# A change to a kernel

A Trainium2 kernel in Tile for eight cores. Each change is traced through the code before it is run; then its result is given, and at the end why.

## The inputs

From the reference program:

~~~python
kernel_name = 'mk_conv_preact_d1_conv_nchw768_a461b6'
_drawn_inputs = setup_float32
def setup_float32(seed: int = 0):
    np.random.seed(seed)
    _w = jnp.asarray
    def _rec_inputs():
        import jax
        import jax.numpy as jnp
        _gk = jax.random.key(0)
        x = -0.0001538 + 1 * jax.random.normal(jax.random.fold_in(_gk, 1), (8, 768, 32, 32), jnp.float32)
        return x
    x = _rec_inputs()
    def _L0_conv_setup():
        import jax, jax.numpy as jnp
        import numpy as np
        HEADS = 12
        key = jax.random.key(0)
        ks = jax.random.split(key, 5)
        B, C, H, W = (8, 768, 32, 32)
        s = 1.0 / np.sqrt(C)
        x = jax.random.normal(ks[0], (B, C, H, W), dtype=jnp.float32)
        Wq = jax.random.normal(ks[1], (C, C), dtype=jnp.float32) * s
        Wk = jax.random.normal(ks[2], (C, C), dtype=jnp.float32) * s
        Wv = jax.random.normal(ks[3], (C, C), dtype=jnp.float32) * s
        Wp = jax.random.normal(ks[4], (C, C), dtype=jnp.float32) * s
        return {'x': x, 'Wq': Wq, 'Wk': Wk, 'Wv': Wv, 'Wp': Wp}
    _L0_conv_all = _L0_conv_setup()
    _L0_conv_in = {k: v for k, v in _L0_conv_all.items() if k in ('Wq', 'Wk', 'Wv', 'Wp', )}
    del _L0_conv_all
    return {
        "x": x,
        "L0_conv_Wq": _L0_conv_in["Wq"],
        "L0_conv_Wk": _L0_conv_in["Wk"],
        "L0_conv_Wv": _L0_conv_in["Wv"],
        "L0_conv_Wp": _L0_conv_in["Wp"],
    }
def setup_float32(seed=0):
    import zlib
    import numpy as np
    out = dict(_drawn_inputs(seed))
    spreads = {}
    factors = {}
    for name, (base, spread) in spreads.items():
        noise = np.random.default_rng([zlib.crc32(name.encode()), seed]).standard_normal(out[name].shape)
        drawn = base * np.exp(spread * noise) if base else spread * noise
        out[name] = jnp.asarray(drawn.astype(out[name].dtype))
    for name, factor in factors.items():
        out[name] = (out[name] * factor).astype(out[name].dtype)
    return out
def setup_inputs():
    return {k: jnp.asarray(v).astype(jnp.bfloat16) for k, v in setup_float32(0).items()}
~~~

## The kernel

This version passes the check below.

~~~python
import ml_dtypes
import numpy as np
import concourse.bass as bass
import concourse.tile as tile
from concourse import mybir
from concourse.kernels.custom_comms.operand import get_peer_info
from concourse.libnrt import PhysicalAddress
from concourse.replica_groups import logical_to_physical_core_id
BF = mybir.dt.bfloat16
F32 = mybir.dt.float32
AF = mybir.ActivationFunctionType
ALU = mybir.AluOpType
ENG = mybir.EngineType
CHUNKS = [(0, 768), (768, 256)]
JP = 2
def input_shard_spec():
    return {"x": (("core_a", "core_b", "hbm"), None, None, None)}
def kernel(tc, ins, outs):
    nc = tc.nc
    xd = ins["x"].rearrange("o (p j) h w -> p (o j) (h w)", j=6)
    outd = outs[0].rearrange("b (p j) h w -> p b j (h w)", j=6)
    wd = {k: ins["L0_conv_W" + k] for k in "qkvp"}
    ident_d = nc.inline_tensor(np.eye(128).astype(ml_dtypes.bfloat16), name="ident_c")
    grp = np.kron(np.eye(32), np.full((4, 4), 1.0 / 24)).astype(np.float32)
    grp_d = nc.inline_tensor(grp, name="grp_c")
    from contextlib import ExitStack
    es = ExitStack()
    pers = es.enter_context(tc.sbuf_pool(name="pers", bufs=1))
    psS = es.enter_context(tc.psum_pool(name="psS", bufs=2))
    psV = es.enter_context(tc.psum_pool(name="psV", bufs=1))
    psM = es.enter_context(tc.psum_pool(name="psM", bufs=2))
    ptp = es.enter_context(tc.sbuf_pool(name="ptp", bufs=6))
    atp = es.enter_context(tc.sbuf_pool(name="atp", bufs=3))
    early = ExitStack()
    ep = early.enter_context(tc.sbuf_pool(name="early", bufs=1))
    x = pers.tile([128, 6, 1024], BF, name="x")
    ident = pers.tile([128, 128], BF, name="ident")
    G = pers.tile([128, 128], F32, name="G")
    kT = pers.tile([128, 6, 1024], BF, name="kT")
    qT = pers.tile([128, 6, 1024], BF, name="qT")
    V = pers.tile([128, 8, 12, 65], BF, name="V")
    aT = pers.tile([128, 6, 1024], BF, name="aT")
    WpT = pers.tile([128, 6, 768], BF, name="WpT")
    xn = ep.tile([128, 6, 1024], BF, name="xn")
    WT = {k: ep.tile([128, 6, 768], BF, name="WT" + k) for k in "qkv"}
    Wn = {k: ep.tile([128, 24, 192], BF, name="Wn" + k) for k in "kqvp"}
    def load_w(k, c0, c1, eng):
        for P in range(4):
            if k == "p":
                src = wd[k].rearrange("(C k) (ci P i) -> P k C ci i", k=32, P=4, i=32)[P]
                for ci in range(6):
                    eng.dma_start(out=Wn[k][32 * P : 32 * P + 32, c0:c1, 32 * ci : 32 * ci + 32], in_=src[:, c0:c1, ci, :])
            else:
                src = wd[k].rearrange("(C k) (P e) -> P k C e", k=32, P=4)[P]
                eng.dma_start(out=Wn[k][32 * P : 32 * P + 32, c0:c1, :], in_=src[:, c0:c1, :])
    load_w("k", 0, 4, nc.scalar)
    for j in range(6):
        nc.sync.dma_start(out=x[:, j, :], in_=xd[:, j, :])
    load_w("q", 0, 4, nc.scalar)
    nc.sync.dma_start(out=G[:], in_=grp_d[:, :])
    nc.sync.dma_start(out=ident[:], in_=ident_d[:, :])
    load_w("v", 0, 12, nc.sync)
    load_w("k", 4, 24, nc.sync)
    load_w("q", 4, 24, nc.sync)
    load_w("v", 12, 24, nc.sync)
    load_w("p", 0, 24, nc.sync)
    nc.gpsimd.memset(V[:, :, :, 64:65], 1.0)
    epst = pers.tile([128, 1], F32, name="epst")
    nc.gpsimd.memset(epst[:], 1e-5)
    warm = pers.tile([128, 1], F32, name="warm")
    nc.scalar.activation(warm[:], epst[:], AF.Sqrt)
    def wt_unit(k, t):
        def go():
            if k == "p":
                src = Wn[k][:, 4 * t : 4 * t + 4, :].rearrange("p C (j i) -> p j C i", j=6)
                dst = WpT
            else:
                src = Wn[k][:, 4 * t : 4 * t + 4, :].rearrange("p C (i j) -> p j C i", j=6)
                dst = WT[k]
            for j in range(6):
                nc.vector.transpose(dst[:, j, 128 * t : 128 * t + 128], src[:, j])
        return go
    DT, AT = (0, 1, 3, 4), (2, 5)
    st = pers.tile([128, 8, 6], F32, name="st")
    sa = pers.tile([128, 4], F32, name="sa")
    junk = ep.tile([128, 1024], BF, name="junk")
    for i, j in enumerate(DT):
        for h in range(2):
            nc.vector.bn_stats(st[:, 2 * i + h, :], x[:, j, 512 * h : 512 * h + 512])
    for i, j in enumerate(AT):
        nc.scalar.activation(junk[:], x[:, j, :], AF.Copy, accum_out=sa[:, i : i + 1])
        nc.scalar.activation(junk[:], x[:, j, :], AF.Square, accum_out=sa[:, 2 + i : 3 + i])
    mv = pers.tile([128, 2], F32, name="mv")
    nc.vector.bn_aggr(mv[:], st[:])
    m2 = pers.tile([128, 2], F32, name="m2")
    sb = pers.tile([128, 2], F32, name="sb")
    nc.vector.tensor_reduce(sb[:], sa[:].rearrange("p (s i) -> p s i", i=2), axis=mybir.AxisListType.X, op=ALU.add)
    nc.vector.tensor_scalar(sb[:], sb[:], 1.0 / 1024, None, op0=ALU.mult)
    nc.vector.scalar_tensor_tensor(mv[:, 1:2], mv[:, 0:1], mv[:, 0:1], mv[:, 1:2], op0=ALU.mult, op1=ALU.add)
    nc.vector.scalar_tensor_tensor(m2[:], mv[:], 4.0, sb[:], op0=ALU.mult, op1=ALU.add)
    gps = psV.tile([128, 2], F32, name="pv0")
    nc.tensor.matmul(gps[:], G[:], m2[:], start=True, stop=True)
    gs = pers.tile([128, 2], F32, name="gs")
    nc.vector.tensor_copy(gs[:], gps[:])
    nvar = pers.tile([128, 1], F32, name="nvar")
    nc.vector.scalar_tensor_tensor(nvar[:], gs[:, 0:1], gs[:, 0:1], gs[:, 1:2], op0=ALU.mult, op1=ALU.subtract)
    sd = pers.tile([128, 1], F32, name="sd")
    nc.scalar.activation(sd[:], nvar[:], AF.Sqrt, bias=epst[:], scale=-1.0)
    rstd = pers.tile([128, 1], F32, name="rstd")
    nc.vector.reciprocal(rstd[:], sd[:])
    nmr = pers.tile([128, 1], F32, name="nmr")
    nc.vector.scalar_tensor_tensor(nmr[:], gs[:, 0:1], -1.0, rstd[:], op0=ALU.mult, op1=ALU.mult)
    for j in range(6):
        if j in (2, 5):
            nc.scalar.activation(xn[:, j, :], x[:, j, :], AF.Identity, bias=nmr[:], scale=rstd[:])
        else:
            nc.vector.tensor_scalar(xn[:, j, :], x[:, j, :], gs[:, 0:1], rstd[:], op0=ALU.subtract, op1=ALU.mult)
    wt_unit("k", 0)()
    wt_unit("q", 0)()
    def qk_unit(k, dst, pair, n0, w):
        def go():
            pm = psM.tile([128, w], F32, name="mt")
            for j in range(6):
                nc.tensor.matmul(pm[:], WT[k][:, j, pair * 128 : pair * 128 + 128], xn[:, j, n0 : n0 + w], start=j == 0, stop=j == 5)
            nc.vector.tensor_copy(dst[:, pair, n0 : n0 + w], pm[:])
        return go
    def v_unit(half, mt):
        def go():
            pm = psM.tile([128, 6, 64], F32, name="mt")
            for j in range(6):
                nc.tensor.matmul(pm[:], xn[:, j, mt * 128 : mt * 128 + 128], WT["v"][:, j, half * 384 : half * 384 + 384], start=j == 0, stop=j == 5)
            nc.vector.tensor_copy(V[:, mt, half * 6 : half * 6 + 6, 0:64], pm[:])
        return go
    macros = []
    for c, (n0, w) in enumerate(CHUNKS):
        nbs = w // 128
        for pair in range(6):
            blocks = [(mt, nb) for mt in range(8) for nb in range(nbs)]
            slots = [blocks[i : i + 4] for i in range(0, len(blocks), 4)]
            for i in range(0, len(slots), 2):
                macros.append((c, pair, slots[i : i + 2], i == 0, i + 2 >= len(slots)))
    first = {}
    last = {}
    fmt = {}
    for i, (c, pair, sl, _, _) in enumerate(macros):
        for q in sl:
            for mt, nb in q:
                fmt.setdefault((c, pair, mt), i)
    for i, (c, pair, _, _, _) in enumerate(macros):
        first.setdefault((c, pair), i)
        last[(c, pair)] = i
    fillers = []
    def add(dl, ea, cost, fn):
        fillers.append((dl, len(fillers), ea, cost, fn))
    for t in range(3):
        add(0.05, 0, 0, wt_unit("v", t))
    for t in range(3, 6):
        add(first[(0, 3)] - 3, 0, 0, wt_unit("v", t))
    for t in range(1, 6):
        add(first[(0, t)] - 2, 0, 0, wt_unit("k", t))
        add(first[(0, t)] - 2, 0, 0, wt_unit("q", t))
    for mt in range(8):
        add(fmt[(0, 0, mt)] + 1, 0, 1180, v_unit(0, mt))
    for mt in range(8):
        add(fmt[(0, 3, mt)] + 1, 0, 1180, v_unit(1, mt))
    for pair in range(6):
        f = first[(0, pair)]
        if pair:
            add(f, 0, 1580, qk_unit("k", kT, pair, 0, 512))
            add(f, 0, 1580, qk_unit("q", qT, pair, 0, 512))
            add(f, 0, 1580, qk_unit("q", qT, pair, 512, 512))
        add(fmt[(0, pair, 4)], 0, 1580, qk_unit("k", kT, pair, 512, 512))
    fillers = fillers
    late = []
    attn = {}
    def tr_unit(c, pair):
        n0, w = CHUNKS[c]
        nbs = w // 128
        def go():
            pm = psM.tile([128, w], BF, name="mt")
            for nb in range(nbs):
                nc.tensor.transpose(pm[:, nb * 128 : nb * 128 + 128], attn[(c, pair)][:, nb, :], ident[:])
            nc.vector.tensor_copy(aT[:, pair, n0 : n0 + w], pm[:])
        return go
    for c, (n0, w) in enumerate(CHUNKS):
        for pair in range(6):
            e = last[(c, pair)] + 2.5
            add(e + 1, e, 66 * w / 128, tr_unit(c, pair))
    for t in range(6):
        add(first[(1, 0)] - 4 + 0.2 * t, 12, 0, wt_unit("p", t))
    state = {}
    def S_mms(k):
        c, pair, slots, _, _ = macros[k]
        n0, w = CHUNKS[c]
        for si, sl in enumerate(slots):
            sp = psS.tile([128, 2, 512], F32, name="S")
            runs = []
            for i, (mt, nb) in enumerate(sl):
                if runs and runs[-1][0] == mt:
                    runs[-1][3] += 1
                else:
                    runs.append([mt, nb, i, 1])
            for mt, nb, i, cnt in runs:
                for h in range(2):
                    r = slice(64 * h, 64 * h + 64)
                    nc.tensor.matmul(
                        sp[:, h, i * 128 : (i + cnt) * 128],
                        kT[r, pair, mt * 128 : mt * 128 + 128],
                        qT[r, pair, n0 + nb * 128 : n0 + (nb + cnt) * 128],
                        start=True, stop=True,
                    )
            pt = ptp.tile([128, 2, 512], BF, name="PT")
            nc.scalar.activation(pt[:], sp[:], AF.Exp, scale=0.125)
            state[(k, si)] = pt
    pvt = {}
    def PV_mms(k):
        c, pair, slots, isf, isl = macros[k]
        n0, w = CHUNKS[c]
        nbs = w // 128
        if isf:
            pvt[0] = psV.tile([128, nbs, 65], F32, name="pv0")
            pvt[1] = psV.tile([128, nbs, 65], F32, name="pv1")
        for si, sl in enumerate(slots):
            pt = state.pop((k, si))
            for i, (mt, nb) in enumerate(sl):
                for h in range(2):
                    nc.tensor.matmul(
                        pvt[h][:, nb, :],
                        pt[:, h, i * 128 : i * 128 + 128],
                        V[:, mt, 2 * pair + h, :],
                        start=(mt == 0 and nb == 0), stop=(mt == 7 and nb == nbs - 1),
                        skip_group_check=True,
                    )
        if isl:
            at = atp.tile([128, nbs, 128], BF, name="attn")
            for h in range(2):
                rc = atp.tile([128, nbs, 1], F32, name="rc%d" % h)
                nc.vector.reciprocal(rc[:], pvt[h][:, :, 64:65])
                nc.vector.tensor_tensor(at[:, :, 64 * h : 64 * h + 64], pvt[h][:, :, 0:64], rc[:].to_broadcast([128, nbs, 64]), op=ALU.mult)
            attn[(c, pair)] = at
    def run_fillers(k, force=False):
        pass
    opened = {}
    def proj_unit(c, j, n0, w, ot, jj, off):
        def go():
            pm = psM.tile([128, w], F32, name="mt")
            for ci in range(6):
                nc.tensor.matmul(pm[:], WpT[:, ci, j : 768 : 6], aT[:, ci, n0 : n0 + w], start=ci == 0, stop=ci == 5)
            nc.vector.tensor_tensor(ot[:, jj, off : off + w], pm[:], x[:, j, n0 : n0 + w], op=ALU.add)
        return go
    ms = tc.manual_schedule(engines={ENG.PE, ENG.Activation})
    ms.__enter__()
    qk_unit("k", kT, 0, 0, 512)()
    qk_unit("q", qT, 0, 0, 512)()
    qk_unit("q", qT, 0, 512, 512)()
    NM = len(macros)
    order = sorted(fillers)
    total = sum(f[3] for f in order)
    nph1 = first[(1, 0)]
    done_cost = 0.0
    def pump(k, lim, budget):
        used = 0.0
        while order:
            f = None
            for g in order:
                if g[2] <= k:
                    f = g
                    break
            if f is None:
                break
            if f[0] > lim and used >= budget:
                break
            order.remove(f)
            f[4]()
            used += f[3]
        return used
    ph1_cost = sum(f[3] for f in order if f[0] < nph1 + 1)
    for k in range(nph1):
        if k > 0:
            pass
        S_mms(k)
        if k > 0:
            PV_mms(k - 1)
        rem = sum(f[3] for f in order if f[0] < nph1)
        pump(k, k + 1, rem / (nph1 - k))
    pump(nph1, nph1, 0)
    early.close()
    lp = es.enter_context(tc.sbuf_pool(name="late", bufs=1))
    otp = es.enter_context(tc.sbuf_pool(name="otp", bufs=1))
    pieces = []
    for c, (n0, w) in enumerate(CHUNKS):
        for j0 in range(0, 6, JP):
            rv = lp.tile([128, 7, JP * w], BF, name="rv_%d_%d" % (c, j0))
            ot = otp.tile([128, JP, w], BF, name="ot_%d_%d" % (c, j0))
            pieces.append((c, j0, rv, ot))
    def add_proj(c):
        n0, w = CHUNKS[c]
        e = last[(c, 5)] + 3.5
        for c2, j0, rv, ot in pieces:
            if c2 != c:
                continue
            for jj in range(JP):
                for o in range(0, w, 512):
                    ww = min(512, w - o)
                    order.append((NM + 1, 10000 + len(order), e, 6 * ww * 0.513, proj_unit(c, j0 + jj, n0 + o, ww, ot, jj, o)))
    add_proj(0)
    order.sort()
    for k in range(nph1, NM):
        S_mms(k)
        PV_mms(k - 1)
        rem = sum(f[3] for f in order if f[2] < NM)
        pump(k, k + 1, rem / (NM - k))
    PV_mms(NM - 1)
    pump(NM + 10, NM + 10, 0)
    add_proj(1)
    pump(NM + 10, NM + 10, 0)
    ms.__exit__(None, None, None)
    with tc.collective(replica_groups=[list(range(8))], shared_outs=[p[2][:] for p in pieces], sems=len(pieces)) as cc:
        for arm in tc.SwitchCoreId([ENG.Pool, ENG.SP], n=128):
            r = arm.logical % 8
            base = arm.logical - r
            pas = [PhysicalAddress.from_phys(logical_to_physical_core_id(base + i, arm.node_id_4), node_id=arm.node_id_4) for i in range(8)]
            if r == 0:
                cc.wait_entry_barrier(synchronizes=[p[2][:] for p in pieces])
                infos = [get_peer_info(pas[i], pas[0]) for i in range(1, 8)]
                tot = sum(bin(i.peer_dma_mask).count("1") for i in infos)
                for i, (c, j0, rv, ot) in enumerate(pieces):
                    n0, w = CHUNKS[c]
                    for jj in range(JP):
                        nc.sync.dma_start(out=outd[:, 0, j0 + jj, n0 : n0 + w], in_=ot[:, jj, :])
                    cc.wait_inc(cc.sems[i], tot, acquire=[rv[:]])
                    for jj in range(JP):
                        nc.sync.dma_start(out=outd[:, 1:8, j0 + jj, n0 : n0 + w], in_=rv[:, :, jj * w : (jj + 1) * w])
            else:
                pi = get_peer_info(pas[r], pas[0])
                for i, (c, j0, rv, ot) in enumerate(pieces):
                    cc.remote_dma(rv[:, r - 1, :], ot[:].rearrange("p j n -> p (j n)"), remote_sem=cc.sems[i], pid=pi.peer_pid, routing_id=pi.peer_routing_id, dma_engine_mask=pi.peer_dma_mask)
    es.close()
~~~

## The check

Each version is built for the chip and then run in the instruction-level simulator with its race detector on. The run must end, and the outputs must be finite and agree with the reference within bounds. A version can fail by a data race, a semaphore race, a deadlock, NaN or inf, wrong values, a read of memory that it has not written, or a refusal by the build. The simulator fills memory that was never written with NaN and refuses most reads of bytes that still belong to an earlier tile. Tile gives a tile its slot at its first write; tiles of one tag take their slots in the order in which the code first writes them, while other ready work may be reordered; a deadlock over slots is found when the kernel is built.

## Change 1, to the kernel above

~~~diff
--- before.py
+++ after.py
@@ -12,7 +12,7 @@
 ALU = mybir.AluOpType
 ENG = mybir.EngineType
 CHUNKS = [(0, 768), (768, 256)]
-JP = 2
+JP = 1
 def input_shard_spec():
     return {"x": (("core_a", "core_b", "hbm"), None, None, None)}
 def kernel(tc, ins, outs):
@@ -53,12 +53,13 @@
             else:
                 src = wd[k].rearrange("(C k) (P e) -> P k C e", k=32, P=4)[P]
                 eng.dma_start(out=Wn[k][32 * P : 32 * P + 32, c0:c1, :], in_=src[:, c0:c1, :])
-    load_w("k", 0, 4, nc.scalar)
+    Wf = {k: ep.tile([128, 768], BF, name="Wf" + k) for k in "kq"}
+    nc.sync.dma_start(out=ident[:], in_=ident_d[:, :])
     for j in range(6):
         nc.sync.dma_start(out=x[:, j, :], in_=xd[:, j, :])
-    load_w("q", 0, 4, nc.scalar)
+    for k in "kq":
+        nc.sync.dma_start(out=Wf[k][:], in_=wd[k][0:128, :])
     nc.sync.dma_start(out=G[:], in_=grp_d[:, :])
-    nc.sync.dma_start(out=ident[:], in_=ident_d[:, :])
     load_w("v", 0, 12, nc.sync)
     load_w("k", 4, 24, nc.sync)
     load_w("q", 4, 24, nc.sync)
@@ -80,7 +81,7 @@
             for j in range(6):
                 nc.vector.transpose(dst[:, j, 128 * t : 128 * t + 128], src[:, j])
         return go
-    DT, AT = (0, 1, 3, 4), (2, 5)
+    DT, AT = (0, 2, 4, 5), (1, 3)
     st = pers.tile([128, 8, 6], F32, name="st")
     sa = pers.tile([128, 4], F32, name="sa")
     junk = ep.tile([128, 1024], BF, name="junk")
@@ -90,12 +91,17 @@
     for i, j in enumerate(AT):
         nc.scalar.activation(junk[:], x[:, j, :], AF.Copy, accum_out=sa[:, i : i + 1])
         nc.scalar.activation(junk[:], x[:, j, :], AF.Square, accum_out=sa[:, 2 + i : 3 + i])
+    for k in "kq":
+        pm = psM.tile([128, 6, 128], BF, name="mt")
+        for j in range(6):
+            nc.tensor.transpose(pm[:, j, :], Wf[k][:, j:768:6], ident[:])
+        nc.scalar.activation(WT[k][:, :, 0:128], pm[:], AF.Copy)
+    sb = pers.tile([128, 2], F32, name="sb")
+    nc.vector.tensor_reduce(sb[:], sa[:].rearrange("p (s i) -> p s i", i=2), axis=mybir.AxisListType.X, op=ALU.add)
+    nc.vector.tensor_scalar(sb[:], sb[:], 1.0 / 1024, None, op0=ALU.mult)
     mv = pers.tile([128, 2], F32, name="mv")
     nc.vector.bn_aggr(mv[:], st[:])
     m2 = pers.tile([128, 2], F32, name="m2")
-    sb = pers.tile([128, 2], F32, name="sb")
-    nc.vector.tensor_reduce(sb[:], sa[:].rearrange("p (s i) -> p s i", i=2), axis=mybir.AxisListType.X, op=ALU.add)
-    nc.vector.tensor_scalar(sb[:], sb[:], 1.0 / 1024, None, op0=ALU.mult)
     nc.vector.scalar_tensor_tensor(mv[:, 1:2], mv[:, 0:1], mv[:, 0:1], mv[:, 1:2], op0=ALU.mult, op1=ALU.add)
     nc.vector.scalar_tensor_tensor(m2[:], mv[:], 4.0, sb[:], op0=ALU.mult, op1=ALU.add)
     gps = psV.tile([128, 2], F32, name="pv0")
@@ -115,8 +121,7 @@
             nc.scalar.activation(xn[:, j, :], x[:, j, :], AF.Identity, bias=nmr[:], scale=rstd[:])
         else:
             nc.vector.tensor_scalar(xn[:, j, :], x[:, j, :], gs[:, 0:1], rstd[:], op0=ALU.subtract, op1=ALU.mult)
-    wt_unit("k", 0)()
-    wt_unit("q", 0)()
+    nc.scalar.activation(warm[:], epst[:], AF.Exp)
     def qk_unit(k, dst, pair, n0, w):
         def go():
             pm = psM.tile([128, w], F32, name="mt")
@@ -184,10 +189,10 @@
         return go
     for c, (n0, w) in enumerate(CHUNKS):
         for pair in range(6):
-            e = last[(c, pair)] + 2.5
-            add(e + 1, e, 66 * w / 128, tr_unit(c, pair))
+            e = last[(c, pair)] + 2
+            add(e + 0.5, e, 66 * w / 128, tr_unit(c, pair))
     for t in range(6):
-        add(first[(1, 0)] - 4 + 0.2 * t, 12, 0, wt_unit("p", t))
+        add(first[(1, 0)] - 14 + 2 * t, 12, 0, wt_unit("p", t))
     state = {}
     def S_mms(k):
         c, pair, slots, _, _ = macros[k]
@@ -250,8 +255,13 @@
         return go
     ms = tc.manual_schedule(engines={ENG.PE, ENG.Activation})
     ms.__enter__()
-    qk_unit("k", kT, 0, 0, 512)()
-    qk_unit("q", qT, 0, 0, 512)()
+    pk = psM.tile([128, 512], F32, name="mt")
+    pq = psM.tile([128, 512], F32, name="mt")
+    for j in (0, 1, 2, 3, 4, 5):
+        nc.tensor.matmul(pk[:], WT["k"][:, j, 0:128], xn[:, j, 0:512], start=j == 0, stop=j == 5)
+        nc.tensor.matmul(pq[:], WT["q"][:, j, 0:128], xn[:, j, 0:512], start=j == 0, stop=j == 5)
+    nc.vector.tensor_copy(kT[:, 0, 0:512], pk[:])
+    nc.scalar.activation(qT[:, 0, 0:512], pq[:], AF.Copy)
     qk_unit("q", qT, 0, 512, 512)()
     NM = len(macros)
     order = sorted(fillers)
@@ -295,7 +305,7 @@
             pieces.append((c, j0, rv, ot))
     def add_proj(c):
         n0, w = CHUNKS[c]
-        e = last[(c, 5)] + 3.5
+        e = last[(c, 5)] + 2
         for c2, j0, rv, ot in pieces:
             if c2 != c:
                 continue
~~~

### Trace

1. The diff, hunk by hunk.
 a. `JP = 1`: `pieces` becomes 12 entries, with 12 `rv` tiles, 12 `ot` tiles and `sems=len(pieces)` = 12.
 b. The scalar-queue loads of `Wn["k"]` and `Wn["q"]`, C 0 to 3, go. `Wf` k/q [128,768] BF arrive in pool `early`, loaded from `wd[k][0:128, :]`. The `ident` load moves earlier.
 c. `DT`/`AT` become (0,2,4,5)/(1,3).
 d. Twelve PE transposes go into two psM tiles of tag `mt`, which ScalarE copies into `WT[k][:, :, 0:128]`. The `sb` lines move above `bn_aggr`.
 e. `wt_unit("k",0)` and `wt_unit("q",0)` go; `activation(warm, epst, AF.Exp)` is added.
 f. `tr_unit` gets earliest point last+2 and deadline last+2.5; the deadlines of `wt_unit("p",t)` become 22 + 2t.
 g. The first k and q units become interleaved groups `pk` and `pq`; `pq` is evacuated by ScalarE.
 h. `add_proj` has e = last + 2.

2. `JP = 1`. For c=0 `rv` is [128,7,768], for c=1 [128,7,256], and `ot` is [128,1,w]. `range(0, 6, 1)` gives j0 = 0..5, and jj is only 0. `proj_unit(c, j0 + jj, ...)` therefore covers j 0..5, as `0,2,4` with jj 0,1 did. Sender: `rv[:, r - 1, :]` is [128,w] and `ot[:].rearrange("p j n -> p (j n)")` is [128,w]; they match. Receiver: `rv[:, :, jj * w : (jj + 1) * w]` is [128,7,w], into `outd[:, 1:8, j0, n0:n0+w]`, [128,7,w]. Row r-1 goes to batch r. For j0=5, c=1, columns 768..1023 of j=5 are written. Every output element is written once.

3. Semaphores: each `cc.sems[i]` gets one `remote_dma` from each of 7 peers, and rank 0 waits for `tot`, the sum of the seven masks' bits. Both loops enumerate `pieces` identically, so index i means the same piece on both sides. No semaphore serves two pieces. Could 12 be too many? The Trainium skill's overview gives 256 per core, far above this count.

4. Space. Late side: rv bytes 6·(10752+3584) = 86016, ot 12288, the same sums as before. Early side grows by 2·1536 = 3072 bytes: xn 12288 + WT 27648 + Wn 36864 + junk 2048 + 3072 = 81920, still below the late side's 98304. The peak therefore does not grow.

5. Does the new transpose yield the old layout? The old path: Wn partition 32P+k, block C, e = 6i+j holds W[32C+k, 192P+6i+j]. The 32×32 transpose puts it at partition 32P+i, column 32C+k. So WT[p, j, m] = W[m, 6p+j]. New: `Wf[k][:, j:768:6]` holds W[m, 6p+j] at partition m, column p; its transpose into `pm[:, j, :]` is [p, m]. The column slice has 128 elements for j=0 (0..762) and for j=5 (5..767). The layouts are identical.

6. Legality of the transposes. Output BF, input BF and `ident` BF agree. `pm` is 6·128·2 = 1536 bytes, inside one bank. The PSUM page of the Trainium skill warns that 2-byte transposes write pairs as 4-byte words; here the step is unit, the run is 128 and each start is a multiple of 256 bytes, so every pair is aligned. It also says each such transpose clears the bank's bits; nothing accumulates in that tile, and the data of earlier j remain. ScalarE reading bf16 from PSUM is allowed, and the output goes to SBUF, so the 4-byte write rule does not apply.

7. Who writes what is now read? `Wn["k"]` C 0..3 is never loaded. Remaining readers: `wt_unit("k",t)` for t in 1..5 reads C 4t..4t+3, i.e. 4..23, covered by `load_w("k", 4, 24, nc.sync)`; q likewise. `v` loads 0..12 and 12..24, p loads 0..24. WT columns 0:128 come from the ScalarE copy, all six j; columns 128t onward from the units. `ident` is loaded before its first read in code order. `Wf` is written whole. No unwritten byte is read.

8. Statistics. `st` has 8 rows from four j times two halves; `sa` columns 0,1 are the sums of j=1,3 and 2,3 their squares. `sb` becomes (sum of means, sum of mean squares). `m2 = 4*mv + sb`, and G scales by 1/24 over four partitions with six j. Any split of four and two works. `sb` is allocated before its first write and read after it. In the xn loop (2,5) is only an engine choice.

9. `warm` gets a second write after Sqrt, same ScalarE queue, `epst` memset earlier. Nobody reads `warm`. If it moved relative to the `sd` Sqrt, table loads are still placed per activation. Harmless.

10. Slots of `mt`, bufs=2. First writes in code order: pm_k, pm_q, pk, pq, then the q unit for 512. pk needs pm_k's ScalarE copy, written earlier; pq needs pm_q's. The interleaved groups lie in two banks, so `start` in one does not clear the other; each starts at j=0 and stops at j=5. The fifth tile needs the VectorE copy of pk or the ScalarE copy of pq, whichever frees its slot first, and each waits only on matmuls already ahead on PE. Manual order on ScalarE: the `pq` copy comes before the first Exp and needs only pq's matmuls, ahead of S_mms(0) on PE. Is there a cycle? PE waits for VectorE's pk copy and ScalarE's pq copy, and neither waits for later PE work. Closed.

11. Earlier `tr_unit`. Macros: six per pair for c=0, two for c=1; nph1=36, NM=48. last(0,p)=6p+5. `attn[(0,p)]` is set in PV_mms(6p+5), called at k=6p+6; the unit may run at k ≥ 6p+7. For p=0: set at 6, run at 7. For p=5: set at k=36; earliest 37, so `pump(36,36,0)` cannot take it. c=1: last = 37+2p, set at 38+2p, run at 39+2p; p=5 is set after the loop and has e=49, taken by pump(58). No missing key. The three `attn` slots are freed no later than before.

12. `add_proj(0)` has e=37, the same macro at which tr(0,5) opens. Could proj be emitted before tr(0,5) writes `aT[:,5,0:768]`? `order.sort()` puts tr's 37.5 ahead of proj's 49, and pump takes the first eligible entry. At k=37, lim 38, tr(0,5) goes first, so proj reads written data. For c=1, `add_proj(1)` comes after a full pump, so all c=1 transposes are already emitted.

13. `wt_unit("p",t)` has deadlines 22..32, all at most 36, ea 12, so all are emitted before `early.close()`, and WpT precedes proj at k ≥ 37. Early readers such as the qk units for pair 5 have unchanged deadlines. Adding zero cost leaves the pump budget unchanged. VectorE waits for the p DMA, which waits on nothing from VectorE.

14. Weighing. The riskiest access is proj at k=37 reading `aT` of pair 5, closed by `order.sort()` with 37.5 before 49; next is the new `WT` block, closed by the index equality in step 5. The two manual-order waits form no cycle. Nothing found leads to a failure; the forecast is a pass, with residual risk in unprinted builder limits for twelve shared outputs.

Verdict before the run: it passes the check (chance of passing: 89 in 100).

### Result

The version passed the check.

## Why change 1 passed

A near version read memory that it had not written, or went out of bounds:

~~~text
concourse.bass_interp.WorkerFailure: Worker process crashed during simulation: 1 (exit code 1), 2 (exit code 1), 3 (exit code 1), 4 (exit code 1), 5 (exit code 1), 6 (exit code 1), 7 (exit code 1), 8 (exit code 1)
Worker 1 raised RuntimeError: Attempt to read data for sbuf tensor aT_121 (id: 12) accessed memory that's uninitialized
(The other workers' errors are in this exception's `raised`, and on stderr.)
~~~

From that version to this one:

~~~diff
--- before.py
+++ after.py
@@ -190,6 +190,6 @@
     for c, (n0, w) in enumerate(CHUNKS):
         for pair in range(6):
-            e = last[(c, pair)] + 2.5
-            add(e + 1, e, 66 * w / 128, tr_unit(c, pair))
+            e = last[(c, pair)] + 2
+            add(e + 0.5, e, 66 * w / 128, tr_unit(c, pair))
     for t in range(6):
         add(first[(1, 0)] - 14 + 2 * t, 12, 0, wt_unit("p", t))
~~~

The place most easily broken is the projection of columns 0 to 767: `proj_unit` reads `aT[:, ci, n0 : n0 + w]` for all six `ci`, and `aT[:,5,0:768]` is written only by `tr_unit(0,5)`. In Tile code a read must follow, in the order written, the line that writes it. `pump` sets that order and knows no data dependence; it takes the first entry of `order` with `g[2] <= k`.

With `last[(0, 5)]` = 35, `add_proj(0)` opens at 35 + 2 = 37. In the near version the transpose opened at 35 + 2.5 = 37.5, so not before k = 38. At k = 37 its `PV_mms(36)` was followed by a pump with only projections eligible and a positive budget, so a projection was emitted first. That fits the message "sbuf tensor aT_121 ... uninitialized"; the message names no instruction, but the matmul in `proj_unit` is the only line that reads `aT`, so a projection is the reader.

Here `e = last[(c, pair)] + 2` opens both at 37, and `order.sort()` puts the transpose's 37.5 before the projection's `NM + 1` = 49. The original kernel was protected by 37.5 against 38.5: k = 38 against k = 39. The rule comes from the code; the message shows the breach.

The trace in hindsight. The forecast was right. Step 12 decided it: it asked whether the projection could precede `tr(0,5)`, and the opening point 37 for both plus the sorted 37.5 and 49 answer it. Step 3's "rank 0 waits for `tot`" is loose: `cc.wait_inc` holds no engine here; the later reads of `rv` wait. The doubt in step 14 about "unprinted builder limits for twelve shared outputs" rested on a guess, and the pass settles it for this build. A simulator pass leaves the chip's behaviour not run.

To carry over. When a change moves the opening point of a hand-scheduled filler, compare it, rounded up to the next loop index, with the opening point of every filler whose output it reads. Where both open at the same index, check that the sort key puts the producer first.
